# A change to a kernel

A Trainium2 kernel in Tile for eight cores. Each change is traced through the code before it is run; then its result is given, and at the end why.

## The inputs

From the reference program:

~~~python
kernel_name = 'mk_conv_seq_d2_conv_nchw64_d6ac4a'
~~~

The reference program's inputs, by name, type and shape, before any split over the cores:

~~~text
x: bfloat16 [8, 64, 256, 256]
L0_conv_gauss_kernel: bfloat16 [9, 9]
L0_conv_w1: bfloat16 [64, 32]
L0_conv_b1: bfloat16 [32]
L0_conv_w2: bfloat16 [32, 1]
L0_conv_b2: bfloat16 [1]
L1_conv_Ws: bfloat16 [9, 64]
L1_conv_bs: bfloat16 [9]
L1_conv_W1: bfloat16 [12, 64]
L1_conv_b1: bfloat16 [12]
L1_conv_W2: bfloat16 [576, 12]
L1_conv_b2: bfloat16 [576]
L1_conv_std_ch: bfloat16 [576]
L1_conv_Wc: bfloat16 [64, 64, 3, 3]
L1_conv_bc: bfloat16 [64]
~~~

## The kernel

This version passes the check below. Parts that the changes do not touch are left out, as marked.

~~~python
import numpy as np
import ml_dtypes
import concourse.bass as bass
import concourse.tile as tile
from concourse import mybir
from concourse.libnrt import (
    PhysicalAddress,
    get_dma_mask_from_physical,
    logical_to_physical_core_id,
)
BF = mybir.dt.bfloat16
F32 = mybir.dt.float32
ALU = mybir.AluOpType
ACT = mybir.ActivationFunctionType
PSUM = bass.MemoryType.PSUM
C = 64
H = 256
W = 256
HID = 32
STD_SPATIAL = 1.4142135623730951 / 3
NBAND = 16
NUNIT = 33
GROUPS = [2, 2, 4, 6, 6, 6, 7]
PIECES = [2] * 14 + [1] * 4
EARLY = 4
ON_ACT = (1, 3, 4)
LOW_ON_ACT = (3,)
SLOT_MODE = "APDPAPDPA"
LOAD_AHEAD = 14
NX, NY = 17, 5
def input_shard_spec():
    return {"x": (("core_a", "core_b", "hbm"), None, None, None)}
class _InOrder:
    def __init__(self, tc, engine):
        self._tc, self._engine = tc, engine
    def __getattr__(self, name):
        call = getattr(self._engine, name)
        def pinned(*a, **k):
            return self._tc.keep_in_program_order(call(*a, **k))
        return pinned
def _constants():
    p = np.arange(128)
    ident = np.eye(128)
    ones_row = np.zeros((128, 159))
    ones_row[:, 63] = 1.0
    ones_row[:, 95] = 1.0
    sw = np.zeros((128, 124))
    for q in range(2):
        for s in range(2):
            base = 64 * q + 32 * s
            sw[base : base + 9, 60 + 2 * q + s] = 1.0 / 8.0
    rb = np.zeros((128, 7 * 128))
    for ug in range(7):
        for q in range(2):
            for s in range(2):
                c0 = ug * 128 + 64 * q + 32 * s
                for c in range(4):
                    rb[32 * c + 4 * ug + 2 * q + s, c0 : c0 + 32] = 1.0
    tapmask = np.zeros((128, 9))
    for t in range(9):
        tapmask[p % 32 == t, t] = 1.0
    blocks = (p[:, None] // 32 == np.arange(4)[None, :]) * 1.0
    bfc = np.concatenate([ident, ones_row, sw, rb, blocks], axis=1)
    avg = np.zeros((128, 128))
    avg[p[:, None] % 64 == p[None, :] % 64] = 0.5
    fc = np.concatenate([avg, tapmask], axis=1)
    return bfc.astype(ml_dtypes.bfloat16), fc.astype(np.float32)
def kernel(tc: tile.TileContext, ins: dict, outs: list) -> None:
    nc = tc.nc
    V, S, G, PE, SP = nc.vector, nc.scalar, nc.gpsimd, nc.tensor, nc.sync
    x = ins["x"]
    out = outs[0]
    bfc_np, fc_np = _constants()
    bfc_d = nc.inline_tensor(bfc_np, name="bfc")
    fc_d = nc.inline_tensor(fc_np, name="fc")
    td = nc.dram_tensor("td", [23 * 24], BF)
    a_d = [nc.dram_tensor(f"a_d{g}", [2, 16, 512], BF) for g in range(8)]
    rz_d = [nc.dram_tensor(f"rz_d{i}", [2, 2048], BF) for i in range(NBAND)]
    enh_d = nc.dram_tensor("enh_d", [C, H, W], BF)
    land = nc.dram_tensor("land", [7, C, H * W], BF)
    npiece = len(PIECES)
    with tc.tile_pool(name="const", bufs=1) as cp:
        bfc = cp.tile(list(bfc_np.shape), BF, name="bfc")
        fc = cp.tile(list(fc_np.shape), F32, name="fcc")
        ident = bfc[:, 0:128]
        onesw = bfc[:, 128:287]
# ... lines 87 to 91 left out
        stats = cp.tile([128, 4 * NBAND, 6], F32, name="stats")
        xrt = [cp.tile([128, 20, W], BF, name=f"xr{k}") for k in range(2)]
# ... lines 94 to 99 left out
        env = locals()
        env["prepare"] = lambda: _prepare(tc, ins, cp, env)
        _stage_a(tc, ins, cp, env)
        with tc.collective(
            replica_groups=[list(range(8))], shared_outs=[land[:, :, :]], sems=npiece
        ) as cc:
            _stage_b(tc, ins, outs, cp, cc, env)
def _prepare(tc, ins, cp, env):
    nc = tc.nc
    V, G, PE = (_InOrder(tc, e) for e in (nc.vector, nc.gpsimd, nc.tensor))
    tapmask, ident = env["tapmask"], env["ident"]
    w = env["w"]
    for name, shape, dt in (
        ("wst", [128, 9], BF), ("bcb", [128, 1], BF), ("bsr", [128, 9], BF), ("wcn", [64, 576], BF),
        ("w1t", [64, 12], BF), ("b1r", [128, 12], BF), ("w2r", [128, 9, 12], BF), ("b2r", [128, 9], BF),
        ("sdr", [128, 9], BF), ("wsb", [128, 64], BF), ("bsc", [128, 1], F32), ("wc", [128, 6, 128], BF),
        ("bct", [128, 1], F32), ("twice", [128, 64], BF), ("wm", [128, 1], F32), ("bsm", [128, 1], F32),
        ("bsd", [128, 9], F32),
    ):
        w[name] = cp.tile(shape, dt, name=name)
# ... lines 120 to 133 left out
    def layout(ptp):
        wst, wm, wsb, bsr, bsm, bsd, bsc, wcn, wc, bct, bcb, twice = (
            w[k] for k in ("wst", "wm", "wsb", "bsr", "bsm", "bsd", "bsc", "wcn", "wc", "bct", "bcb", "twice")
        )
        V.tensor_copy(bct[:], bcb[:])
# ... lines 139 to 153 left out
        V.tensor_copy(twice[64:128, :], ident[64:128, 64:128])
        V.memset(wc[:], 0.0)
        wcv = wcn[:].rearrange("o (c t)->o c t", t=9)
        pw = ptp.tile([128, 14, 64], BF, name="pw", tag="pt")
        for t in range(9):
            for s in range(2):
                PE.transpose(
                    pw[64 * s : 64 * s + 64, t, :], wcv[:, :, t], ident[0:64, 0:64], tile_position=(0, 64 * s)
                )
        V.tensor_copy(wc[64:128, 0:3, 0:64], pw[64:128, 3:6, :])
        V.tensor_copy(wc[0:64, 3:6, 64:128], pw[0:64, 3:6, :])
        V.tensor_copy(wc[0:64, 0:3, 0:64], pw[0:64, 0:3, :])
        V.tensor_copy(wc[64:128, 0:3, 64:128], pw[64:128, 0:3, :])
        V.tensor_copy(wc[0:64, 3:6, 0:64], pw[0:64, 6:9, :])
        V.tensor_copy(wc[64:128, 3:6, 64:128], pw[64:128, 6:9, :])
    return layout
def _stage_a(tc, ins, cp, env):
    nc = tc.nc
    V, S, G, PE = (_InOrder(tc, e) for e in (nc.vector, nc.scalar, nc.gpsimd, nc.tensor))
    SP = _InOrder(tc, nc.sync)
# ... lines 174 to 176 left out
    with (
        tc.tile_pool(name="a1", bufs=1) as p1,
        tc.tile_pool(name="a2", bufs=2) as p2,
        tc.tile_pool(name="pk", bufs=1, space=PSUM) as pk,
        tc.tile_pool(name="pt", bufs=2, space=PSUM) as ptp,
        tc.tile_pool(name="pl", bufs=4, space=PSUM) as plp,
        tc.tile_pool(name="pz", bufs=1, space=PSUM) as pzp,
    ):
        xs = p1.tile([128, 33, 136, 8], BF, name="xs")
        xrt, xfirst = env["xrt"], env["xfirst"]
        def load_x(m, queue):
            xr = xrt[m % 2]
            o = 4 if m == 0 else 0
            n = 20 if m in (0, 7) else 16
            r0 = 16 * m
            for b in range(2):
                lo, hi = r0, r0 + 16
                if m == 0 and b == 1:
                    lo -= 4
                if m == 7 and b == 0:
                    hi += 4
                i0 = o - (r0 - lo)
                queue.dma_start(
                    out=xr[64 * b : 64 * b + 64, i0 : i0 + hi - lo, :],
                    in_=x[0, :, b * 128 + lo : b * 128 + hi, :],
# ... lines 202 to 204 left out
            if m == 7:
                G.memset(xr[64:128, 16:20, :], 0.0)
            return xr, o, n
        warm = p1.tile([128, 1], F32, name="warm")
        G.memset(warm[:], 0.0)
        S.activation(warm[:], warm[:], ACT.Exp)
        w1s = p1.tile([128, 32], BF, name="w1s")
        b1t = p1.tile([128, 1], BF, name="b1t")
        w2s = p1.tile([128, 1], BF, name="w2s")
        b2t = p1.tile([128, 1], BF, name="b2t")
# ... lines 215 to 220 left out
        tt = p1.tile([23, 24], BF, name="tt")
# ... lines 222 to 225 left out
        gw = p1.tile([128, 192], BF, name="gw")
        G.dma_start(out=gw[:, 0:184], in_=bass.AP(td, 0, [[24, 16], [1, 8], [1, 184]]))
        G.dma_start(out=fc[:], in_=env["fc_d"][:, :])
        w1b = p1.tile([128, 64], BF, name="w1b")
        V.memset(w1b[:], 0.0)
        w2w = p1.tile([128, 238], BF, name="w2w")
        V.memset(w2w[:], 0.0)
        onec = p1.tile([128, 1], F32, name="onec")
# ... lines 234 to 237 left out
        b1f = p1.tile([128, 1], F32, name="b1f")
        V.tensor_copy(b1f[:], b1t[:])
        b2f = p1.tile([128, 1], F32, name="b2f")
        gm = p1.tile([128, 2, 64], BF, name="gm")
        G.memset(xs[:, 0, :, 0:4], 0.0)
        G.memset(xs[:, 32, :, 4:8], 0.0)
        def strips(m, e):
            xr, o, n = chunks[m]
            d0 = 0 if m == 0 else 16 * m + 4
            v = xr[:, 0:n, 4:252].rearrange("p r (k d)->p k r d", d=8)
            e.tensor_copy(xs[:, 1:32, d0 : d0 + n, :], v)
            e.tensor_copy(xs[:, 0, d0 : d0 + n, 4:8], xr[:, 0:n, 0:4])
            e.tensor_copy(xs[:, 32, d0 : d0 + n, 0:4], xr[:, 0:n, 252:256])
        hss = {}
        def kmap_hidden(k, jj, e=S, early=False):
            xr, o, n = chunks[k]
            hp = (plp if early else pk).tile([128, 512], F32, name="hp", tag="lp" if early else "hp")
# ... lines 255 to 260 left out
            hs = p2.tile([128, 512], BF, name="hs", bufs=9)
            if e is S:
                S.activation(hs[:], hp[:], ACT.Relu, bias=b1f[:, 0:1], scale=1.0)
            else:
                V.tensor_scalar(
                    out=hs[:], in0=hp[:], scalar1=b1f[:, 0:1], scalar2=0.0, op0=ALU.add, op1=ALU.max
                )
            hss[(k, jj)] = hs
        def kmap_sum(k):
            ksp = pk.tile([128, 128], F32, name="ksp", tag="hp")
            for jj in range(4):
                hs = hss.pop((k, jj))
                for ch in range(4):
                    off = 110 - 32 * ch - 2 * jj - 8 * (k % 2)
                    PE.matmul(
                        ksp[:], w2w[:, off : off + 128], hs[:, 128 * ch : 128 * ch + 128],
                        start=jj == 0 and ch == 0, stop=jj == 3 and ch == 3,
                    )
            t0 = p1.tile([128, 128], F32, name="t0")
            S.activation(t0[:], ksp[:], ACT.Relu, bias=b2f[:, 0:1], scale=20.0)
            t1 = p1.tile([128, 128], F32, name="t1")
            S.activation(t1[:], t0[:], ACT.Square, bias=onec[:, 0:1], scale=1.0)
            return t1
        def kmap_out(t1, k):
            t2 = p1.tile([128, 128], F32, name="t2")
            V.reciprocal(t2[:], t1[:])
            at = p1.tile([128, 128], BF, name="at")
            V.tensor_scalar(out=at[:], in0=t2[:], scalar1=-4.5, scalar2=None, op0=ALU.mult)
            SP.dma_start(out=a_d[k][:, :, :].rearrange("b j (h n)->h (b j) n", h=4), in_=at[:])
        bts, zps, rzbs, abs_, xts, lps, ts, enhs = ({} for _ in range(8))
        def load_a(i, halves=(0, 1)):
            for b in halves:
                ab = p2.tile([128, 2048], BF, name="ab", bufs=3)
                SP.dma_start(
                    out=ab[:],
                    in_=bass.AP(a_d[i // 2], b * 8192 + (i % 4) * 2048, [[0, 128], [1, 2048]]),
                )
                abs_[(i, b)] = ab
        def exponents(i, b):
            bt = p2.tile([128, 2, 32, 64], BF, name="bt", bufs=5)
            av = abs_.pop((i, b))[:].rearrange("p (r j c)->p j r c", r=8, j=32)
            for side in range(2):
                gv = gm[:, side, :].rearrange("p (r c)->p r c", r=8).unsqueeze(1)
                bv = bt[:, side, :, :].rearrange("p j (r c)->p j r c", r=8)
                V.tensor_tensor(
                    out=bv, in0=av, in1=gv.to_broadcast([128, 32, 8, 8]), op=ALU.mult
                )
            bts[(i, b)] = bt
        def exps(i, b):
            S.activation(bts[(i, b)][:], bts[(i, b)][:], ACT.Exp)
        def sums(i):
            zp = pzp.tile([128, 64], F32, name="zp")
            zps[i] = zp
            for j in range(32):
                for side in range(2):
                    for b in range(2):
                        PE.matmul(
                            zp[64 * b : 64 * b + 64, :], onesw[:, 63 - j : 127 - j],
                            bts[(i, b)][:, side, j, :],
                            start=(j == 0 and side == 0), stop=(j == 31 and side == 1),
                            tile_position=(0, 64 * b),
                        )
        def inverse_sums(i):
            rz = p2.tile([128, 64], BF, name="rz")
# ... lines 325 to 330 left out
            rzb = p2.tile([128, 2048], BF, name="rzb")
# ... lines 332 to 337 left out
        CUTS = (0, 7, 14, 21, 27, 33)
        def turn(i, e):
            if e == 0:
                xts[i] = p2.tile([128, 33, 128], BF, name="xt")
            k0, n = CUTS[e], CUTS[e + 1] - CUTS[e]
            pt = ptp.tile([128, 7, 128], BF, name="pt")
            for k in range(n):
                PE.transpose(
                    pt[:, k, :],
                    xs[:, k0 + k, 8 * i : 8 * i + 16, :].rearrange("p r d->p (r d)"),
                    ident,
                )
            if e in ON_ACT:
                S.copy(xts[i][:, k0 : k0 + n, :], pt[:, 0:n, :])
            else:
                V.tensor_copy(xts[i][:, k0 : k0 + n, :], pt[:, 0:n, :])
        def lows(i, cidx):
            lp = plp.tile([128, 512], F32, name="lp")
# ... lines 356 to 368 left out
        def take_low(i, cidx):
            if cidx == 0:
                ts[i] = p2.tile([128, 2048], BF, name="t", bufs=2)
            e = S.copy if cidx in LOW_ON_ACT or i == NBAND - 1 else V.tensor_copy
            e(ts[i][:, 512 * cidx : 512 * cidx + 512], lps.pop((i, cidx))[:])
        def divide(i, e=G):
            t = ts[i]
            e.tensor_tensor(out=t[:], in0=t[:], in1=rzbs.pop(i)[:], op=ALU.mult)
        def add_x(i, engines=(G, G)):
            t = ts.pop(i)
            enh = p2.tile([128, 8, W], BF, name="enh", bufs=3)
            enhs[i] = enh
            ev = enh[:].rearrange("p r (j c)->p j r c", c=8)
            tv = t[:].rearrange("p (j r c)->p j r c", j=32, r=8)
            for h, e in enumerate(engines):
                e.tensor_tensor(
                    out=ev[:, :, :, 4 * h : 4 * h + 4],
# ... lines 386 to 389 left out
        def store(i):
            SP.dma_start(
                out=enh_d[:, :, :].rearrange("c (b r) w->b c (r w)", b=2)[:, :, 2048 * i : 2048 * i + 2048],
                in_=enhs[i][:].rearrange("p r w->p (r w)"),
            )
        def statistics(i):
            ef = enhs.pop(i)[:].rearrange("p r w->p (r w)")
            for q in range(4):
                V.bn_stats(stats[:, 4 * i + q, :], ef[:, 512 * q : 512 * q + 512])
# ... lines 399 to 436 left out
        for i in range(NBAND):
            nxt = i + 1 < NBAND
            if i > 0 and nxt:
                divide(i - 1)
                add_x(i - 1)
            if nxt:
                exps(i + 1, 0)
                exponents(i + 1, 1)
            k = (i + 3) // 2 if i % 2 and i < 12 else None
            if i + 2 < NBAND:
                load_a(i + 2)
            t1 = kmap_sum(k) if k is not None else None
            def hide():
                if items and 0 < i < 11:
                    kmap_hidden(*items.pop(0))
            if nxt:
# ... lines 453 to 468 left out
            hide()
            if t1 is not None:
                kmap_out(t1, k)
            if i + 2 < NBAND:
                exponents(i + 2, 0)
            for cidx in range(2, 4):
                take_low(i, cidx)
            if nxt and i > 1:
                store(i - 2)
                statistics(i - 2)
# ... lines 479 to 488 left out
            if i in (11, 12):
                for u in (2 * i - 22, 2 * i - 21):
                    for s in range(2):
                        lo, hi = 8 * u - 2 + s, 8 * u + 7 + s
                        a = max(lo, 0)
                        SP.dma_start(
                            out=xfirst[u][64 * s : 64 * s + 64, a - lo : hi - lo, 1:257], in_=enh_d[:, a:hi, :]
# ... lines 496 to 507 left out
def _stage_b(tc, ins, outs, cp, cc, env):
    nc = tc.nc
    V, S, G, PE, SP = nc.vector, nc.scalar, nc.gpsimd, nc.tensor, nc.sync
# ... lines 511 to 515 left out
    with (
        tc.tile_pool(name="b1", bufs=1) as p1,
        tc.tile_pool(name="bf", bufs=16) as pf,
        tc.tile_pool(name="b2", bufs=3) as p2,
    ):
        w = env["w"]
        wsb, bsc, wc, twice, bct, w1t, b1r, w2r, b2r, sdr = (
            w[k] for k in ("wsb", "bsc", "wc", "twice", "bct", "w1t", "b1r", "w2r", "b2r", "sdr")
        )
        G, PE, V, S = (_InOrder(tc, e) for e in (nc.gpsimd, nc.tensor, nc.vector, nc.scalar))
        msel = p1.tile([128, 9, 128], BF, name="msel")
        mselp = p1.tile([128, 3, 128], BF, name="mselp")
        rstd = p1.tile([128, 1], F32, name="rstd")
        nb = p1.tile([128, 1], F32, name="nb")
        with (
            tc.tile_pool(name="pm", bufs=2, space=PSUM) as pmp,
            tc.tile_pool(name="ps", bufs=1, space=PSUM) as psp,
            tc.tile_pool(name="pf", bufs=2, space=PSUM) as pfp,
        ):
            xbuf = env["xfirst"] + [p1.tile([128, 9, 258], BF, name=f"xu{i}")[:] for i in range(EARLY, NX)]
            ybuf = [p1.tile([128, 5, 258], BF, name=f"y{i}") for i in range(NY)]
            for i in range(EARLY, NX):
                G.memset(xbuf[i][:, :, 0:258:257], 0.0)
            for i in range(NY):
                G.memset(ybuf[i][:, :, 0:258:257], 0.0)
            first = np.cumsum([0] + PIECES).tolist()
            piece_of = {u: pi for pi in range(npiece) for u in range(first[pi], first[pi + 1])}
            xu, fs, sfn_of, ys, ots, sps, ssq = {}, {}, {}, {}, {}, {}, {}
            rp_use = []
            def pf_tile(*a, **k):
                while rp_use and rp_use[0] in on_vector:
                    vector_step()
                rp_use.clear()
                return pfp.tile(*a, **k)
            on_vector = []
            def vector_step(n=1):
                for _ in range(min(n, len(on_vector))):
                    on_vector.pop(0)()
            def mm(*a, **k):
                return PE.matmul(*a, **k)
            def load(u):
                last = u == NUNIT - 1
                nr = 3 if last else 9
                xt = xbuf[u % NX]
                xu[u] = xt
                if u < EARLY:
                    return
                if last:
                    G.memset(xt[:, 0:nr, :], 0.0)
                for s in range(2):
                    lo, hi = 8 * u - 2 + s, 8 * u - 2 + s + nr
                    a, b = max(lo, 0), min(hi, H)
                    SP.dma_start(
                        out=xt[64 * s : 64 * s + 64, a - lo : b - lo, 1:257], in_=enh_d[:, a:b, :]
                    )
            def normalise(u, e=V):
                xt = xu[u]
                def norm(ps, r0, r1):
                    e.tensor_scalar(
                        out=xt[ps, r0:r1, 1:257], in0=xt[ps, r0:r1, 1:257],
                        scalar1=rstd[ps, 0:1], scalar2=nb[ps, 0:1], op0=ALU.mult, op1=ALU.add,
                    )
                if u == 0:
                    norm(slice(0, 128), 2, 9)
                    norm(slice(64, 128), 1, 2)
                elif u == NUNIT - 1:
                    norm(slice(0, 128), 0, 1)
                    norm(slice(0, 64), 1, 2)
                else:
                    norm(slice(0, 128), 0, 9)
            def dims(u):
                return (1, 256) if u == NUNIT - 1 else (2, 512)
            def xrows(u, r0, n):
                return xu[u][:, r0 : r0 + 2 * n - 1 : 2, :]
            def filt(u):
                nq, n = dims(u)
                np_ = 64 * nq
                fp = pf_tile([128, 512], F32, name="fp", tag="fp")
                for q in range(nq):
                    mm(
                        fp[64 * q : 64 * q + 64, 0:n], wsb[:],
                        xrows(u, 4 * q + 1, n // 256)[:, :, 1:257],
                        start=True, stop=True, tile_position=(0, 64 * q),
                    )
                f = pf.tile([128, 512], BF, name="f")
                fs[u] = f
                S.activation(f[0:np_, 0:n], fp[0:np_, 0:n], ACT.Identity, bias=bsc[0:np_, 0:1], scale=1.0)
                sq = p2.tile([128, 512], BF, name="sq", bufs=8)
                if u < groups[0][-1] + 1:
                    S.activation(sq[0:np_, 0:n], fp[0:np_, 0:n], ACT.Square, bias=bsc[0:np_, 0:1], scale=1.0)
                else:
                    on_vector.append(
                        lambda: V.tensor_tensor(
                            out=sq[0:np_, 0:n], in0=f[0:np_, 0:n], in1=f[0:np_, 0:n], op=ALU.mult
                        )
                    )
                ssq[u] = sq
            def square_sum(us):
                vector_step(len(on_vector))
                ss = pf_tile([128, 128], F32, name="ss", tag="fp")
                for ug, u in enumerate(us):
                    nq, n = dims(u)
                    np_ = 64 * nq
                    sq = ssq.pop(u)
                    for c in range(n // 128):
                        end = max(v for v in us if dims(v)[1] > 128 * c)
                        mm(
                            ss[32 * c : 32 * c + 32, :], sw[0:np_, 60 - 4 * ug : 92 - 4 * ug],
                            sq[0:np_, 128 * c : 128 * c + 128],
                            start=ug == 0, stop=u == end, tile_position=(0, 32 * c),
                        )
                sd = p1.tile([128, 128], F32, name="sd")
                S.activation(sd[:], ss[:], ACT.Sqrt)
                rc = p1.tile([128, 128], BF, name="rc")
                rs = p2.tile([128, 512], BF, name="rs", bufs=2)
                def inverse():
                    V.tensor_scalar(
                        out=sd[:], in0=sd[:], scalar1=1.0 / STD_SPATIAL, scalar2=1e-10 / STD_SPATIAL,
                        op0=ALU.mult, op1=ALU.add,
                    )
                    with nc.allow_low_precision("bf16 filters"):
                        V.reciprocal(rc[:], sd[:])
                def spread_out():
                    V.tensor_tensor(
                        out=rs[:].rearrange("p (b n)->p b n", b=4),
                        in0=rc[:].unsqueeze(1).to_broadcast([128, 4, 128]),
                        in1=env["blocks"].unsqueeze(2).to_broadcast([128, 4, 128]), op=ALU.mult,
                    )
                on_vector.append(inverse)
                on_vector.append(spread_out)
                for v in us:
                    sfn_of[v] = (rs, v - us[0])
            def scale_filters(u):
                nq, n = dims(u)
                np_ = 64 * nq
                rs, ug = sfn_of[u]
                rp = pf_tile([128, 512], F32, name="rp", tag="fp")
                mm(rp[:, 0:n], rb[:, ug, :], rs[:, 0:n], start=True, stop=True)
                f = fs[u]
                def apply():
                    V.tensor_tensor(out=f[0:np_, 0:n], in0=f[0:np_, 0:n], in1=rp[0:np_, 0:n], op=ALU.mult)
                on_vector.append(apply)
                rp_use.append(apply)
            SLOTS = [("P", 0, 0), ("P", 0, 1), ("P", 1, 0), ("P", 1, 1), ("P", 2, 0), ("P", 2, 1), ("S", 0), ("S", 1), ("S", 2)]
            def slots_of(u):
                if u < NUNIT - 1:
                    return [(u, k, sl) for k, sl in enumerate(SLOTS)]
                return [(u, k, ("1", k)) for k in range(9)]
            pts = {}
            def spread(slot):
                u, k, sl = slot
                nq, n = dims(u)
                f = fs[u]
                mp = pmp.tile([128, 2, 512], F32, name="mp")
                if sl[0] == "P":
                    dx, q = sl[1:]
                    for s in range(2):
                        p0 = 64 * q + 32 * s
                        mm(mp[:, s, :], mselp[p0 : p0 + 32, dx, :], f[p0 : p0 + 32, :],
                           start=True, stop=True, tile_position=(p0, 0))
                    xv = xu[u][:, 4 * q : 4 * q + 4, dx : dx + 256].rearrange("p (a s) w->p s a w", s=2)
                    n0 = 2
                else:
                    t = 6 + sl[1] if sl[0] == "S" else sl[1]
                    for q in range(nq):
                        mm(mp[:, q, 0:n], msel[64 * q : 64 * q + 64, t, :], f[64 * q : 64 * q + 64, 0:n],
                           start=True, stop=True, tile_position=(64 * q, 0))
                    dy, dx = t // 3, t % 3
                    xv = xrows(u, dy, nq * n // 256)[:, :, dx : dx + 256].rearrange("p (q a) w->p q a w", q=nq)
                    n0 = nq
                pt = p2.tile([128, 2, 512], BF, name="pt", bufs=8)
                pts[(u, k)] = pt
                def pv(ap):
                    return ap[:, 0:n0, 0:n].rearrange("p q (a w)->p q a w", w=256)
                mode = SLOT_MODE[k]
                if mode == "D":
                    V.tensor_tensor(out=pv(pt), in0=pv(mp), in1=xv, op=ALU.mult)
                else:
                    mt = p2.tile([128, 2, 512], BF, name="mt", bufs=5)
                    S.copy(mt[:, 0:n0, 0:n], mp[:, 0:n0, 0:n])
                    if mode == "P":
                        G.tensor_tensor(out=pv(pt), in0=pv(mt), in1=xv, op=ALU.mult)
                    else:
                        return lambda: V.tensor_tensor(out=pv(pt), in0=pv(mt), in1=xv, op=ALU.mult)
            def add_up(slot):
                u, k, sl = slot
                nq, n = dims(u)
                order = orders[u]
                if k == order[0]:
                    sps[u] = psp.tile([128, 2, 512], F32, name="sp")
                sp, pt = sps[u], pts.pop((u, k))
                if sl[0] == "P":
                    q = sl[2]
                    mine = [j for j in order if SLOTS[j][0] == "S" or SLOTS[j][2] == q]
                    for s in range(2):
                        mm(sp[64 * s : 64 * s + 64, q, :], twice[:], pt[:, s, :],
                           start=k == mine[0], stop=k == mine[-1], tile_position=(0, 64 * s))
                else:
                    for q in range(nq):
                        mine = [j for j in order if sl[0] == "1" or SLOTS[j][0] == "S" or SLOTS[j][2] == q]
                        mm(sp[:, q, 0:n], ident, pt[:, q, 0:n], start=k == mine[0], stop=k == mine[-1])
                if k == order[-1]:
                    leaky(u)
            def leaky(u):
                nq, n = dims(u)
                sp = sps.pop(u)
                y = ybuf[u % NY]
                ys[u] = y
                sb = p2.tile([128, 2, 512], BF, name="sb", bufs=2)
                S.copy(sb[:, 0:nq, 0:n], sp[:, 0:nq, 0:n])
                lk = p2.tile([128, 2, 512], BF, name="lk", bufs=2)
                npair = 4 if nq == 2 else 1
                before = ys.get(u - 1)
                def rest():
                    V.tensor_scalar(
                        out=lk[:, 0:nq, 0:n], in0=sb[:, 0:nq, 0:n], scalar1=0.1, scalar2=None, op0=ALU.mult
                    )
                    V.tensor_tensor(
                        out=y[:, 0:npair, 1:257],
                        in0=sb[:, 0:nq, 0:n].rearrange("p q (a w)->p (q a) w", w=256),
                        in1=lk[:, 0:nq, 0:n].rearrange("p q (a w)->p (q a) w", w=256), op=ALU.max,
                    )
                    if u == 0:
                        V.memset(y[0:64, 0, :], 0.0)
                    if u == NUNIT - 1:
                        V.memset(y[64:128, 0, :], 0.0)
                    if u > 0:
                        V.tensor_copy(before[:, 4, :], y[:, 0, :])
                on_vector.append(rest)
            convs = {}
            def conv(u, h, e):
                pi = piece_of[u]
                if u == first[pi] and h == 0 and e == 0:
                    ots[pi] = p2.tile([128, 8, 256], BF, name="ot")
                y = ys[u]
                if e == 0:
                    convs[(u, h)] = pf_tile([128, 2, 256], F32, name="cp", tag="fp")
                c_ = convs[(u, h)]
                for kx in range(3):
                    mm(
                        c_[:], wc[:, 3 * e + kx, :], y[:, 2 * h + e : 2 * h + e + 2, kx : kx + 256],
                        start=e == 0 and kx == 0, stop=e == 1 and kx == 2,
                    )
                if e == 0:
                    return
                ot = ots[pi]
                a = 4 * (u - first[pi]) + 2 * h
                V.scalar_tensor_tensor(
                    out=ot[:, a : a + 2, :], in0=c_[:], scalar=bct[:, 0:1],
                    in1=xrows(u, 4 * h + 2, 2)[:, :, 1:257], op0=ALU.add, op1=ALU.add,
                )
                if h == 1 and u == first[pi + 1] - 1:
                    ship(pi)
            def ship(pi):
                r0, r1 = 8 * first[pi], 8 * first[pi + 1]
                npair = (r1 - r0) // 2
                ot = ots.pop(pi)
                for arm in tc.SwitchCoreId([mybir.EngineType.Pool, mybir.EngineType.SP], n=128):
                    lg = arm.logical
                    r = lg % 8
                    if r == 0:
                        if pi == 0:
                            cc.wait_entry_barrier(synchronizes=[land[:, :, :]])
                        for s in range(2):
                            SP.dma_start(
                                out=out[0, :, r0:r1, :].rearrange("c (a b) w->b c a w", b=2)[s],
                                in_=ot[64 * s : 64 * s + 64, 0:npair, :],
                            )
                        v = land[:, :, W * r0 : W * r1]
                        cc.wait_inc(cc.sems[pi], 3 * 16 + 4 * 8, acquire=[v])
                        SP.dma_start(
                            out=out[1:8].rearrange("r c h w->(r c) (h w)")[:, W * r0 : W * r1],
                            in_=v.rearrange("r c n->(r c) n"),
                        )
                    else:
                        dst = logical_to_physical_core_id(lg - r, arm.node_id_4, trn_type="TRN2")
                        pa = PhysicalAddress.from_phys(dst)
                        cc.remote_dma(
                            land[r - 1, :, W * r0 : W * r1].rearrange("c (a b w)->b c a w", b=2, w=W),
                            ot[:, 0:npair, :].rearrange("p a w->p (a w)"),
                            remote_sem=cc.sems[pi],
                            pid=pa.pnc,
                            routing_id=pa.rid,
                            dma_engine_mask=get_dma_mask_from_physical(int(arm) % 128, dst),
                        )
            groups, u0 = [], 0
            for g in GROUPS:
                groups.append(list(range(u0, u0 + g)))
                u0 += g
            assert u0 == NUNIT
            for u in range(min(NUNIT, LOAD_AHEAD)):
                load(u)
            X_ = mybir.AxisListType.X
            mv = p1.tile([128, 2], F32, name="mv")
            V.bn_aggr(mv[:], stats[:].rearrange("p a b->p (a b)"))
            m2 = p1.tile([128, 2], F32, name="m2")
            V.tensor_copy(m2[:, 0:1], mv[:, 0:1])
            V.scalar_tensor_tensor(
                out=m2[:, 1:2], in0=mv[:, 0:1], scalar=mv[:, 0:1], in1=mv[:, 1:2], op0=ALU.mult, op1=ALU.add
            )
            mp0 = pmp.tile([128, 2, 512], F32, name="mp")
            PE.matmul(mp0[:, 0, 0:2], avg, m2[:], start=True, stop=True)
            ms = p1.tile([128, 2], F32, name="ms")
            V.tensor_copy(ms[:], mp0[:, 0, 0:2])
            var = p1.tile([128, 1], F32, name="var")
            V.scalar_tensor_tensor(
                out=var[:], in0=ms[:, 0:1], scalar=ms[:, 0:1], in1=ms[:, 1:2], op0=ALU.mult, op1=ALU.subtract
            )
            V.tensor_scalar(out=var[:], in0=var[:], scalar1=0.0, scalar2=-1.0, op0=ALU.min, op1=ALU.mult)
            V.tensor_scalar(out=var[:], in0=var[:], scalar1=1e-5, scalar2=None, op0=ALU.add)
            S.activation(var[:], var[:], ACT.Sqrt)
# ... lines 827 to 834 left out
            pooled = p1.tile([128, 1], F32, name="pooled")
# ... lines 836 to 838 left out
            pob = p1.tile([64, 128], BF, name="pob")
            V.tensor_copy(pob[:], pooled[0:64, :].to_broadcast([64, 128]))
            hb = pmp.tile([128, 2, 512], F32, name="mp")
# ... lines 842 to 844 left out
            hv = p1.tile([128, 12], F32, name="hv")
            V.tensor_tensor(out=hv[:], in0=hb[:, 0, 0:12], in1=b1r[:], op=ALU.add)
            V.tensor_scalar(out=hv[:], in0=hv[:], scalar1=0.0, scalar2=None, op0=ALU.max)
            pr = p1.tile([128, 9, 12], F32, name="pr")
            V.tensor_tensor(out=pr[:], in0=w2r[:], in1=hv[:].unsqueeze(1).to_broadcast([128, 9, 12]), op=ALU.mult)
            cf = p1.tile([128, 9], F32, name="cf")
            V.reduce_sum(cf[:], pr[:], axis=X_)
            V.tensor_tensor(out=cf[:], in0=cf[:], in1=b2r[:], op=ALU.add)
            cm = p1.tile([128, 1], F32, name="cm")
# ... lines 854 to 856 left out
            c2 = p1.tile([128, 9], F32, name="c2")
            V.tensor_tensor(out=c2[:], in0=cf[:], in1=cf[:], op=ALU.mult)
            cv = p1.tile([128, 1], F32, name="cv")
# ... lines 860 to 867 left out
                out=cf[:], in0=cf[:], scalar=cv[:, 0:1], in1=sdr[:], op0=ALU.mult, op1=ALU.mult
            )
            cq = p1.tile([128, 4, 32], BF, name="cq")
            V.tensor_copy(cq[:, :, 0:9], cf[:].unsqueeze(1).to_broadcast([128, 4, 9]))
            ctq = pmp.tile([128, 2048], BF, name="ctq", tag="mp")
            PE.transpose(ctq[:, 0:128], cq[:].rearrange("p a t->p (a t)"), ident)
            ce = p1.tile([128, 2, 2, 32], BF, name="ce")
            G.memset(ce[:], 0.0)
            for s in range(2):
                ps = slice(64 * s, 64 * s + 64)
                V.tensor_copy(ce[ps, :, s, 0:9], cf[ps, :].unsqueeze(1).to_broadcast([64, 2, 9]))
            vector_step()
            ctp = pmp.tile([128, 2048], BF, name="ctp", tag="mp")
            PE.transpose(ctp[:, 0:128], ce[:].rearrange("p q s t->p (q s t)"), ident)
            V.tensor_tensor(
                out=mselp[:].rearrange("p d (e c)->p d e c", e=2),
                in0=ctq[:, 0:128].rearrange("p (e c)->p e c", e=2).unsqueeze(1).to_broadcast([128, 3, 2, 64]),
                in1=tapmask[:, 0:6].rearrange("p (e d)->p d e", d=3).unsqueeze(3).to_broadcast([128, 3, 2, 64]),
                op=ALU.mult,
            )
            cts = p1.tile([128, 128], BF, name="cts")
            V.tensor_copy(cts[:], ctp[:, 0:128])
            for t in (6, 7, 8, 0, 1, 2, 3, 4, 5):
                G.tensor_scalar(
                    out=msel[:, t, :], in0=cts[:], scalar1=tapmask[:, t : t + 1], scalar2=None, op0=ALU.mult
                )
            queue = []
            group_of = {u: gi for gi, g in enumerate(groups) for u in g}
            nfilt = len(groups[0])
            nnorm = EARLY
            def window(u):
                nonlocal nfilt
                if u + LOAD_AHEAD < NUNIT:
                    load(u + LOAD_AHEAD)
                gi = group_of[u]
                g = groups[gi]
                todo, closes = [], False
                if gi + 1 < len(groups):
                    nx = groups[gi + 1]
                    k = u - g[0] + 1
                    goal = nx[0] + (len(nx) if k >= len(g) - 1 else -(-len(nx) * k // (len(g) - 1)))
                    todo = list(range(nfilt, max(goal, nfilt)))
                    nfilt = max(goal, nfilt)
                    closes = bool(todo) and nfilt == nx[0] + len(nx)
                nonlocal nnorm
                for v in range(nnorm, min(nnorm + 2, u + 10, NUNIT)):
                    on_vector.append(lambda v=v: normalise(v))
                    nnorm = v + 1
                later = u + 1 < NUNIT and sfn_of.get(u + 1) is None
                work = []
                if u + 1 < NUNIT and not later:
                    work.append((1, lambda: scale_filters(u + 1)))
                work += [(1, lambda v=v: filt(v)) for v in todo]
                if closes:
                    work.append((len(nx), lambda: square_sum(nx)))
                if later:
                    work.append((1, lambda: scale_filters(u + 1)))
                convs_ = [(3, lambda it=(u - 2, h, e): conv(*it)) for h in range(2) for e in range(2) if u >= 2]
                while convs_ or work:
                    if convs_:
                        queue.append(convs_.pop(0))
                    if work:
                        queue.append(work.pop(0))
            def take(batches_left):
                goal = sum(wt for wt, _ in queue) / max(1, batches_left)
                got = 0
                while queue and got + queue[0][0] / 2 <= goal + 0.01:
                    wt, f = queue.pop(0)
                    got += wt
                    f()
            def drain():
                while queue:
                    queue.pop(0)[1]()
            allslots = [s for u in range(NUNIT) for s in slots_of(u)]
            batches = [allslots[i : i + 2] for i in range(0, len(allslots), 2)]
            due = {}
            for b, batch in enumerate(batches):
                for u, k, _ in batch:
                    due[(u, k)] = b + (2 if SLOT_MODE[k] == "P" else 1)
            orders = {u: sorted(range(9), key=lambda k: (due[(u, k)], k)) for u in range(NUNIT)}
            started = -1
            waiting = []
            for b, batch in enumerate(batches):
                products = []
                for slot in batch:
                    u = slot[0]
                    if u > started:
                        drain()
                        vector_step(len(on_vector))
                        started = u
                        window(u)
                    products.append(spread(slot))
                    waiting.append((due[slot[:2]], slot))
                vector_step(1 if len(on_vector) < 4 else 2)
                for product in products:
                    if product is not None:
                        product()
                ready = [w for w in waiting if w[0] <= b]
                waiting = [w for w in waiting if w[0] > b]
                older = min((w[1][0] for w in ready), default=0)
                for w in ready:
                    if w[1][0] == older:
                        add_up(w[1])
                take((9 * (u + 1) - 2 * b) // 2)
                for w in ready:
                    if w[1][0] != older:
                        add_up(w[1])
            for w in waiting:
                add_up(w[1])
            vector_step(len(on_vector))
            drain()
            for h in range(2):
                for e in range(2):
                    conv(NUNIT - 2, h, e)
~~~

## The check

Each version is built for the chip and then run in the instruction-level simulator with its race detector on. The run must end, and the outputs must be finite and agree with the reference within bounds. A version can fail by a data race, a semaphore race, a deadlock, NaN or inf, wrong values, a read of memory that it has not written, or a refusal by the build. The simulator fills memory that was never written with NaN and refuses most reads of bytes that still belong to an earlier tile. Tile gives a tile its slot at its first write; tiles of one tag take their slots in the order in which the code first writes them, while other ready work may be reordered; a deadlock over slots is found when the kernel is built. The race detector takes semaphore waits and drains, with what follows from them, as order. Queue order serves between TensorE's matmuls and transposes, except in the row-tile case below; on another engine it does not order a compute instruction's write after an earlier compute instruction's read, whatever the distance. It also counts as data races, when nothing orders them, two engines on one PSUM bank and 32-partition quadrant, reads included; two matmuls from different row tiles of one tiling mode into one bank and quadrant; and two Pool instructions in which different Q7 cores both read or both write the same 16 partitions, the cores being counted from each operand's start partition. A wait on an engine's compute instruction covers its earlier compute instructions. Most reads of SBUF or PSUM bytes last written under another tensor's name are refused, padding included.

## Change 1, to the kernel above

~~~diff
--- before.py
+++ after.py
@@ -21,7 +21,7 @@
 NBAND = 16
 NUNIT = 33
 GROUPS = [2, 2, 4, 6, 6, 6, 7]
-PIECES = [2] * 14 + [1] * 4
+PIECES = [2] * 11 + [1] * 10
 EARLY = 4
 ON_ACT = (1, 3, 4)
 LOW_ON_ACT = (3,)
@@ -683,7 +683,7 @@
                     dy, dx = t // 3, t % 3
                     xv = xrows(u, dy, nq * n // 256)[:, :, dx : dx + 256].rearrange("p (q a) w->p q a w", q=nq)
                     n0 = nq
-                pt = p2.tile([128, 2, 512], BF, name="pt", bufs=8)
+                pt = p2.tile([128, 2, 512], BF, name="pt", bufs=12)
                 pts[(u, k)] = pt
                 def pv(ap):
                     return ap[:, 0:n0, 0:n].rearrange("p q (a w)->p q a w", w=256)
@@ -691,7 +691,7 @@
                 if mode == "D":
                     V.tensor_tensor(out=pv(pt), in0=pv(mp), in1=xv, op=ALU.mult)
                 else:
-                    mt = p2.tile([128, 2, 512], BF, name="mt", bufs=5)
+                    mt = p2.tile([128, 2, 512], BF, name="mt", bufs=6)
                     S.copy(mt[:, 0:n0, 0:n], mp[:, 0:n0, 0:n])
                     if mode == "P":
                         G.tensor_tensor(out=pv(pt), in0=pv(mt), in1=xv, op=ALU.mult)
@@ -742,22 +742,18 @@
                     if u > 0:
                         V.tensor_copy(before[:, 4, :], y[:, 0, :])
                 on_vector.append(rest)
-            convs = {}
-            def conv(u, h, e):
+            def conv(u, h):
                 pi = piece_of[u]
-                if u == first[pi] and h == 0 and e == 0:
+                if u == first[pi] and h == 0:
                     ots[pi] = p2.tile([128, 8, 256], BF, name="ot")
                 y = ys[u]
-                if e == 0:
-                    convs[(u, h)] = pf_tile([128, 2, 256], F32, name="cp", tag="fp")
-                c_ = convs[(u, h)]
-                for kx in range(3):
-                    mm(
-                        c_[:], wc[:, 3 * e + kx, :], y[:, 2 * h + e : 2 * h + e + 2, kx : kx + 256],
-                        start=e == 0 and kx == 0, stop=e == 1 and kx == 2,
-                    )
-                if e == 0:
-                    return
+                c_ = pf_tile([128, 2, 256], F32, name="cp", tag="fp")
+                for e in range(2):
+                    for kx in range(3):
+                        mm(
+                            c_[:], wc[:, 3 * e + kx, :], y[:, 2 * h + e : 2 * h + e + 2, kx : kx + 256],
+                            start=e == 0 and kx == 0, stop=e == 1 and kx == 2,
+                        )
                 ot = ots[pi]
                 a = 4 * (u - first[pi]) + 2 * h
                 V.scalar_tensor_tensor(
@@ -922,14 +918,14 @@
                     work.append((len(nx), lambda: square_sum(nx)))
                 if later:
                     work.append((1, lambda: scale_filters(u + 1)))
-                convs_ = [(3, lambda it=(u - 2, h, e): conv(*it)) for h in range(2) for e in range(2) if u >= 2]
+                convs_ = [(6, lambda it=(u - 2, h): conv(*it)) for h in range(2) if u >= 2]
                 while convs_ or work:
                     if convs_:
                         queue.append(convs_.pop(0))
                     if work:
                         queue.append(work.pop(0))
-            def take(batches_left):
-                goal = sum(wt for wt, _ in queue) / max(1, batches_left)
+            def take(left):
+                goal = sum(wt for wt, _ in queue) / max(1, left)
                 got = 0
                 while queue and got + queue[0][0] / 2 <= goal + 0.01:
                     wt, f = queue.pop(0)
@@ -940,13 +936,20 @@
                     queue.pop(0)[1]()
             allslots = [s for u in range(NUNIT) for s in slots_of(u)]
             batches = [allslots[i : i + 2] for i in range(0, len(allslots), 2)]
-            due = {}
+            plan, waiting, orders = [], [], {u: [] for u in range(NUNIT)}
             for b, batch in enumerate(batches):
-                for u, k, _ in batch:
-                    due[(u, k)] = b + (2 if SLOT_MODE[k] == "P" else 1)
-            orders = {u: sorted(range(9), key=lambda k: (due[(u, k)], k)) for u in range(NUNIT)}
+                waiting += [(b + (2 if SLOT_MODE[slot[1]] == "P" else 1), slot) for slot in batch]
+                ready = []
+                if b % 2 == 1 or b == len(batches) - 1:
+                    ready = [slot for due, slot in waiting if due <= b or b == len(batches) - 1]
+                    waiting = [w for w in waiting if w[1] not in ready]
+                    ready.sort(key=lambda slot: (slot[0], slot[2][0] != "P", slot[1]))
+                    for slot in ready:
+                        orders[slot[0]].append(slot[1])
+                plan.append(ready)
+            chances = [len(ready) == 0 or ready[0][0] != ready[-1][0] for ready in plan]
+            last_batch = {slot[0]: b for b, batch in enumerate(batches) for slot in batch}
             started = -1
-            waiting = []
             for b, batch in enumerate(batches):
                 products = []
                 for slot in batch:
@@ -957,25 +960,20 @@
                         started = u
                         window(u)
                     products.append(spread(slot))
-                    waiting.append((due[slot[:2]], slot))
                 vector_step(1 if len(on_vector) < 4 else 2)
                 for product in products:
                     if product is not None:
                         product()
-                ready = [w for w in waiting if w[0] <= b]
-                waiting = [w for w in waiting if w[0] > b]
-                older = min((w[1][0] for w in ready), default=0)
-                for w in ready:
-                    if w[1][0] == older:
-                        add_up(w[1])
-                take((9 * (u + 1) - 2 * b) // 2)
-                for w in ready:
-                    if w[1][0] != older:
-                        add_up(w[1])
-            for w in waiting:
-                add_up(w[1])
+                older = min((slot[0] for slot in plan[b]), default=0)
+                for slot in plan[b]:
+                    if slot[0] == older:
+                        add_up(slot)
+                if chances[b]:
+                    take(sum(chances[b : last_batch[u] + 1]))
+                for slot in plan[b]:
+                    if slot[0] != older:
+                        add_up(slot)
             vector_step(len(on_vector))
             drain()
             for h in range(2):
-                for e in range(2):
-                    conv(NUNIT - 2, h, e)
+                conv(NUNIT - 2, h)
~~~

### Trace

1. Hunks, in order.
 - `PIECES` becomes `[2] * 11 + [1] * 10`: 21 pieces, so `sems=npiece` goes from 18 to 21, and `first`, `piece_of` and `ship` sizes change.
 - Tag `pt` goes from 8 to 12 buffers, tag `mt` from 5 to 6.
 - `conv(u, h, e)` becomes `conv(u, h)`: one `pf_tile` (tag `fp`, PSUM, 2 buffers) with six matmuls, then the vector add.
 - `convs_` has two items of weight 6 per unit instead of four of weight 3; `take`'s parameter is renamed.
 - `due` and the old `orders` give way to `plan`, `orders`, `chances`, `last_batch`.
 - The batch loop calls `add_up` from `plan[b]`, and `take` only where `chances[b]`.
 - The tail calls `conv(NUNIT - 2, h)`.

2. PIECES. 22 + 10 = 32 units, 0..31, and conv runs for u = 0..31, so `piece_of` covers every call. `ot` has 8 rows; a two-unit piece uses a = 0..7 and a one-unit piece a = 0..3. One-unit pieces were shipped before with the same `3 * 16 + 4 * 8`, which does not depend on piece size. The index range closes.

3. Space. One `pt` or `mt` buffer is 2*512*2 = 2048 B, so growth is 5*2048 = 10240 B. p2: sq 8192, rs 2048, pt 24576, mt 12288, sb 4096, lk 4096, ot 12288 = 67584. pf: 16384. b1: 13 x-tiles at 4672 padded = 60736, 5 y-tiles at 2592 = 12960, msel and mselp 3072, the other printed tiles about 2720. Printed const tiles: bfc 2624, fcc 576, stats 1536, xrt 20480, weights 3584 = 28800. The sum is about 192256. If the left-out `xfirst` has four tiles of its own (18688), it is about 210944 against about 208 KiB usable, as the Trainium skill's page "SBUF — State Buffer" states. The exact total needs unseen lines; nothing printed exceeds the limit.

4. Slots of `pt`. At odd b, the slots of batch b and the P-mode slots of b-1 stay waiting: at most 4. Two more batches add 4, so at most 8 are live against 12 buffers. No slot deadlock.

5. `sp` has one buffer. Could unit u's first `add_up` come before the last of u-1? SLOT_MODE is A P D P A P D P A. Slot k=7 (P) of u-1 is due no later than u's k=0 in both alignments (7 and 8 in one batch, or 8 paired with the next 0), and `ready.sort` places the older unit first. `leaky(u-1)` therefore precedes u's first matmul. Start and stop flags come from `orders`, filled in the execution order; at b = 148 everything left becomes ready. This closes.

6. What does `conv` read? For h=1, e=1 it reads `y[:, 3:5, ...]`, rows 3 and 4. Row 4 of unit v's y is written only by `V.tensor_copy(before[:, 4, :], y[:, 0, :])` inside `rest` of unit v+1. That closure is only queued by `on_vector.append(rest)`; `vector_step` emits it. Question: is `rest(u-1)` emitted before `conv(u-2, 1)`? Tile tracks dependencies from traced accesses, so a reader traced before its writer gets no wait on that writer.

7. First unit with convs, u=2. Its slots have indices 18..26, batches 9..13. Unit 1's k=7 and k=8 are in batch 8. k=7 is P, due 10, so at b=9 it is not ready, and it is taken at b=11. `orders[1]` ends with 7, hence `leaky(1)` runs at b=11.

8. The queue at b=9. `drain()` and a full `vector_step` run first, then `window(2)`. `nnorm` is 8, so normalise(8) and (9) are queued. g=[2,3], nx=[4..7], k=1 gives goal 8: filt 4..7 and `square_sum` of weight 4. The queue is conv(0,0) 6, scale_filters(3) 1, conv(0,1) 6, four filts at 1, square_sum 4: total 21. `vector_step(1)` emits normalise(8). `plan[9]` has only unit 1, so `chances[9]` is False.

9. b=10. `vector_step(1)` emits normalise(9), leaving `on_vector` empty. `plan[10]` is empty, so there is a chance. chances 10..13: True, True (11 holds unit 1's k=7 and unit 2's k=0,1,2), True, and False (13 holds unit 2 only). left = 3, goal 7. conv(0,0): 3 <= 7.01, got 6. scale_filters(3): 6.5 <= 7.01, got 7; it queues `apply` and puts it in `rp_use`. conv(0,1): 10 > 7.01, stop.

10. b=11. `vector_step(1)` pops that `apply`. Then `add_up` of unit 1's k=7 calls `leaky(1)`, which queues `rest(1)`. Now `take` has left = 2 and total 6+4+4 = 14, goal 7. conv(0,1): 3 <= 7.01, so it is traced now.

11. Does `pf_tile` flush `rest(1)`? Its loop is `while rp_use and rp_use[0] in on_vector`. `rp_use[0]` is the `apply` emitted in step 10, no longer in `on_vector`; the loop does nothing. `leaky` itself emits only `S.copy`. No other line between emits `rest(1)`. So conv(0,1) reads row 4 of `ybuf[0]` before its copy is traced.

12. Who wrote those bytes? `G.memset(ybuf[i][:, :, 0:258:257], 0.0)` writes columns 0 and 257 only. `rest(0)` writes rows 0..3 (`npair` = 4) and one memset on row 0. Row 4, columns 1..256, of y0 has no writer at that point. With kx=0 the matmul reads columns 0..255 of it: columns 1..255 never written under that name, and possibly bytes of an earlier pool. Such a read is refused or finds NaN.

13. Another trip, u=26: total 13, left 3, goal 4.33; b=bs+1 takes conv(24,0) alone. At bs+2 `leaky(25)` queues rest, scale_filters(27) queues apply behind it, and conv(24,1) (1+3 <= 4.01) makes `pf_tile` emit both. There the flush saves the order, so the fault depends on the queue weights. At u=6 (F = 8) and u=18 the pattern of u=2 returns, with older ring contents in row 4.

14. PSUM use of the merged conv: one `fp` tile, six matmuls with start on the first and stop on the last, read at once by the vector add. No bank is shared across groups, and holding no half-finished tile makes slot pressure lower. This closes.

15. Weighing. Program order fixes step 11 whatever the scheduling: the copy is traced after its reader, and the first affected read meets unwritten columns. Wrong values in later units would come afterwards. The forecast is a refused read of memory never written.

Verdict before the run: it reads memory that it has not written, or goes out of bounds (chance of passing: 4 in 100).

### Result

The version read memory that it had not written, or went out of bounds.

~~~text
concourse.bass_interp.WorkerFailure: Worker process crashed during simulation: 1 (exit code 1), 2 (exit code 1), 3 (exit code 1), 4 (exit code 1), 5 (exit code 1), 6 (exit code 1), 7 (exit code 1), 8 (exit code 1)
Worker 1 raised RuntimeError: Attempt to read data for sbuf tensor y0_6106 (id: 267) accessed memory that's potentially conflicting with
- xs_120 (line 185, id: 11)
(The other workers' errors are in this exception's `raised`, and on stderr.)
~~~

## Trying a fix

Steps 11 and 12 found this fault. `y0_6106` (id 267) is `ybuf[0]`, whose row 4 is unwritten; `xs_120` (line 185, id 11) is the earlier tile whose bytes lie there. The repair must emit `rest(u + 1)` before `conv(u, 1)` reads.

~~~diff
--- before.py
+++ after.py
@@ -748,4 +748,6 @@
                     ots[pi] = p2.tile([128, 8, 256], BF, name="ot")
                 y = ys[u]
+                if h == 1:
+                    vector_step(len(on_vector))
                 c_ = pf_tile([128, 2, 256], F32, name="cp", tag="fp")
                 for e in range(2):
~~~

Every `conv(u, 1)` now empties `on_vector` first. This needs `leaky(u + 1)` to have run: only one `take` comes before it in a window, with left at least 3 and a queue total of at most 22, so its goal stays below the 9 or 10 that `conv(u, 1)` requires. Queued closures read only producers already traced, and no buffer is added. The main risk is a second fault hidden in the 21 pieces or their semaphores. Chance of passing: 88 in 100.

The patched version passed the check.

The pass is consistent with every `conv(u, 1)` now following its writer; the patched version was not run on a chip. The patch cures the fault, and gives up some spacing of deferred vector work: it also issues closures queued behind `rest`. A flush between the older `add_up` calls and `take` would be another place (not run). "row 4 is unwritten" is too wide: the memset wrote columns 0 and 257.

## Why change 1 failed

Rule, from how Tile tracks accesses: dependencies follow the order of issue, so a reader gets no wait on a copy issued later. Before the change `leaky(1)` ran at b=10, where of the `h == 1` half only `conv(0, 1, 0)`, reading rows 2 and 3, was issued; b=11's `vector_step` emitted `rest(1)` before `conv(0, 1, 1)`. A chip would be harmed too: the failing program convolves stale bytes (not run).

The trace in hindsight. Steps 6 to 12 decided it; the recount of b=9 to b=11 holds, and the message settles step 12's "possibly bytes of an earlier pool".

Step 6's "written only by" is too wide: `G.memset` also writes columns 0 and 257 of row 4, as step 12 says; for columns 1 to 256 it holds.

Step 13 is false for u=26 and for u=6. "(1+3 <= 4.01)": after `conv(24, 0)` the queue holds 7 with two chances, goal 3.5, so 4 > 3.51 and `conv(24, 1)` waits until bs+3. There `vector_step(1)` emits `rest(25)` first, so "`pf_tile` emit both" is wrong as well. "older ring contents in row 4" fails for u=6: unit 4 is the first to use y4 (4 % 5), so columns 1 to 256 of its row 4 are unwritten too; for u=18 it stands.

Step 3's total rests on left-out lines and an assumed size for `xfirst`; the build reached simulation. `LOAD_AHEAD` can stay at 14 in the patched version: `drain()` issues what is left of unit u-3's convs before `window(u)` calls `load(u + 14)`, which refills that unit's slot.

To carry over. When a change regroups or reweights work drawn from a queue while other writes sit in a list of deferred closures, check for each reader that its writer's closure is issued before it in every unit, since Tile gives no wait on a write issued later. When a reader is postponed, recheck the ring of every buffer it reads.
